# A change to a kernel

A Trainium2 kernel in raw Bass. Each change is traced through the code before it is run; then its result is given, and at the end why.

## The inputs

From the reference program:

~~~python
kernel_name = 'mk_dlrm_tower_d1_rec_r8_a581c6'
~~~

The reference program's inputs, by name, type and shape:

~~~text
r_dense_features: float32 [2048, 128]
ids: int32 [2048, 26]
tbl_0: float32 [1250, 128]
tbl_1: float32 [125000, 128]
tbl_2: float32 [12500, 128]
tbl_3: float32 [1250, 128]
tbl_4: float32 [1000, 128]
tbl_5: float32 [1250, 128]
tbl_6: float32 [1250, 128]
tbl_7: float32 [12500, 128]
tbl_8: float32 [1250, 128]
tbl_9: float32 [1000, 128]
tbl_10: float32 [1250, 128]
tbl_11: float32 [1000, 128]
tbl_12: float32 [1000, 128]
tbl_13: float32 [12500, 128]
tbl_14: float32 [1000, 128]
tbl_15: float32 [1250, 128]
tbl_16: float32 [1250, 128]
tbl_17: float32 [12500, 128]
tbl_18: float32 [12500, 128]
tbl_19: float32 [1250, 128]
tbl_20: float32 [1000, 128]
tbl_21: float32 [1000, 128]
tbl_22: float32 [1250, 128]
tbl_23: float32 [12500, 128]
tbl_24: float32 [12500, 128]
tbl_25: float32 [1000, 128]
W_top1: float32 [607, 512]
b_top1: float32 [512]
W_top2: float32 [512, 256]
b_top2: float32 [256]
W_top3: float32 [256, 1]
~~~

## The kernel

This version passes the check below.

~~~python
from contextlib import ExitStack
import concourse.bass as bass
from concourse import mybir
BATCH, DIM = 2048, 128
ROWS = (1250, 125000, 12500, 1250, 1000, 1250, 1250, 12500, 1250, 1000, 1250, 1000, 1000, 12500, 1000, 1250,
        1250, 12500, 12500, 1250, 1000, 1000, 1250, 12500, 12500, 1000)
FIELDS = len(ROWS)
SHORT = 1000
GATHERED = [f for f in range(FIELDS) if ROWS[f] != SHORT]
ONE_HOT = [f for f in range(FIELDS) if ROWS[f] == SHORT]
PARTS = 8
PART_ROWS = SHORT // PARTS
VECTORS = FIELDS + 1
TRANSPOSED = 1 + len(GATHERED)
PAIRS = VECTORS * (VECTORS - 1) // 2
DELTAS = VECTORS // 2
PAD = 32
TILE = 128
TILES = 2
CHUNK = TILES * TILE
CHUNKS = BATCH // CHUNK
QUADS = 4
GROUPS = TILE // QUADS
CHUNK_GROUPS = CHUNK // QUADS
BANK = 512
BATCH_VECTORS = BANK // TILE
BATCHES = -(-TRANSPOSED // BATCH_VECTORS)
HOT_FIELDS = BANK // CHUNK
HOT_BATCHES = -(-len(ONE_HOT) // HOT_FIELDS)
HOT_BUFFERS = 4
BANK_GROUPS = 4
STEP_GROUPS = 2 * BANK_GROUPS
STEPS = GROUPS // STEP_GROUPS
STEP_FIELDS = 2 * BANK // CHUNK
INDEX_STEPS = len(ONE_HOT) // STEP_FIELDS
HIDDEN1, HIDDEN2 = 512, 256
PAIR_TILES = 3
PAIR_ROWS = PAIRS // PAIR_TILES
KTILES = PAIR_TILES + 1
MTILES1, MTILES2 = HIDDEN1 // 128, HIDDEN2 // 128
STAGES = 4
WRAP = VECTORS + DELTAS - 1
SLOT = QUADS * CHUNK_GROUPS
SLOTS = VECTORS * WRAP + (VECTORS + 1) * (VECTORS - 1) + 1
FIRST_SLOT = VECTORS * (WRAP - DELTAS)
def batch_vectors(b):
    return range(b * BATCH_VECTORS, min((b + 1) * BATCH_VECTORS, TRANSPOSED))
def build(nc, dense, ids, tables, w1, b1, w2, b2, w3, out):
    fp32, fp32r, fp16, int32 = mybir.dt.float32, mybir.dt.float32r, mybir.dt.float16, mybir.dt.int32
    ALU, ACT = mybir.AluOpType, mybir.ActivationFunctionType
    scratch = nc.dram_tensor("scratch", (SLOTS, QUADS, CHUNK_GROUPS), fp32, kind="Internal").ap()
    with ExitStack() as ctx:
        def sb(name, shape, dt=fp32):
            return ctx.enter_context(nc.sbuf_tensor(name, shape, dt))
        def ps(name, shape):
            return ctx.enter_context(nc.psum_tensor(name, shape, fp32))
        def sem(name):
            return ctx.enter_context(nc.semaphore(name))
        identity = sb("identity", [128, 128])
        identity16 = sb("identity16", [128, 128], fp16)
        row_of_int = sb("row_of_int", [128, PARTS], int32)
        row_of = sb("row_of", [128, PARTS])
        ids_sb = sb("ids_sb", [TILE, BATCH // TILE, FIELDS], int32)
        index = [sb(f"index{t}", [TILE, FIELDS], int32) for t in range(TILES)]
        hot_ids = sb("hot_ids", [TILE, TILES, len(ONE_HOT)], fp16)
        hot_ids_all = sb("hot_ids_all", [128, len(ONE_HOT), CHUNK])
        one_hot = sb("one_hot", [PART_ROWS, HOT_BUFFERS, PARTS, CHUNK], fp32r)
        high = sb("high", [PART_ROWS, len(ONE_HOT), PARTS, DIM], fp32r)
        low = sb("low", [PART_ROWS, len(ONE_HOT), PARTS, DIM], fp32r)
        rows = [sb(f"rows{t}", [TILE, TRANSPOSED, DIM]) for t in range(TILES)]
        vectors = sb("vectors", [DIM, CHUNK, PAD])
        products = sb("products", [128, VECTORS, CHUNK_GROUPS])
        features = sb("features", [128, KTILES, CHUNK])
        w1_sb = sb("w1_sb", [128, KTILES, HIDDEN1])
        w1_again = sb("w1_again", [128, HIDDEN1])
        w2_sb = sb("w2_sb", [128, MTILES1, HIDDEN2])
        w3_sb = sb("w3_sb", [128, MTILES2])
        b1_sb = sb("b1_sb", [128, MTILES1])
        b2_sb = sb("b2_sb", [128, MTILES2])
        hidden1 = sb("hidden1", [128, MTILES1, CHUNK])
        hidden2 = sb("hidden2", [128, MTILES2, CHUNK])
        y_sb = sb("y_sb", [1, BATCH])
        stage = [sb(f"stage{n}", [128, PARTS, DIM]) for n in range(2)] + [
            x[:, :, :].rearrange("p k (h d) -> p (k h) d", d=DIM) for x in (features, hidden1)]
        moved = ps("moved", [128, 2, BANK])
        gram = ps("gram", [128, 2, 2, BANK])
        mlp = ps("mlp", [128, 2, 2, CHUNK])
        ids_loaded = sem("ids_loaded")
        dense_loaded = [sem(f"dense_loaded{t}") for t in range(TILES)]
        table_loaded = [sem(f"table_loaded{n}") for n in range(STAGES)]
        weights_loaded = sem("weights_loaded")
        constants_made = sem("constants_made")
        identity16_made = sem("identity16_made")
        index_ready = [sem(f"index_ready{t}") for t in range(TILES)]
        hot_ids_ready = sem("hot_ids_ready")
        rows_loaded = [[sem(f"rows_loaded{t}_{b}") for b in range(BATCHES)] for t in range(TILES)]
        high_made = sem("high_made")
        low_made = sem("low_made")
        rows_numbered = sem("rows_numbered")
        weights_summed = sem("weights_summed")
        dense_kept = sem("dense_kept")
        one_hot_made = sem("one_hot_made")
        batch_ready = sem("batch_ready")
        batch_kept = sem("batch_kept")
        step_ready = sem("step_ready")
        step_kept = sem("step_kept")
        scratch_written = sem("scratch_written")
        pairs_loaded = sem("pairs_loaded")
        layer_ready = sem("layer_ready")
        layer_kept = sem("layer_kept")
        out_written = sem("out_written")
        CHUNK_BATCHES = TILES * BATCHES + HOT_BATCHES
        CHUNK_STEPS = TILES * STEPS + INDEX_STEPS
        assert CHUNK_BATCHES % 2 == CHUNK_STEPS % 2 == HOT_BATCHES % 2 == INDEX_STEPS % 2 == 0
        SCRATCH_DMAS = 2 * QUADS
        WEIGHTS = 7
        LAYER = 4
        CONSTANTS = 5
        def tile_batch(t, b):
            return HOT_BATCHES + t * BATCHES + b
        def hot_batch(n):
            return HOT_BATCHES + TILES * BATCHES + n
        def tile_step(t, s, last):
            return INDEX_STEPS + t * (STEPS + (0 if last else INDEX_STEPS)) + s
        def index_step(n):
            return INDEX_STEPS + STEPS + n
        def chunks(engine, chunk):
            chunk(0, True, False)
            with engine.Fori(1, CHUNKS - 1) as c:
                chunk(c, False, False)
            chunk(CHUNKS - 1, False, True)
        block = ctx.enter_context(nc.Block())
        @block.sync
        def _(sp):
            def load_dense(at, t):
                sp.dma_start(rows[t][:, 0, :], dense[bass.ds(at, TILE), :]).then_inc(dense_loaded[t], 16)
            def load_table(n):
                sp.dma_start(stage[n % STAGES][0:PART_ROWS, :, :],
                             tables[ONE_HOT[n]].rearrange("(p k) d -> p k d", k=PARTS))\
                    .then_inc(table_loaded[n % STAGES], 16)
            sp.dma_start(ids_sb[:, :, :], ids.rearrange("(t p) f -> p t f", p=TILE)).then_inc(ids_loaded, 16)
            for n in range(STAGES):
                load_table(n)
            for t in range(TILES):
                load_dense(t * TILE, t)
            for n in range(STAGES, len(ONE_HOT)):
                sp.wait_ge(low_made, n - STAGES + 1)
                load_table(n)
            for into, source in (
                (w1_sb[0:PAIR_ROWS, 0:PAIR_TILES, :], w1[0:PAIRS, :].rearrange("(k p) n -> p k n", p=PAIR_ROWS)),
                (w1_sb[:, PAIR_TILES, :], w1[PAIRS:PAIRS + DIM, :]),
                (w1_again[:, :], w1[PAIRS + DIM:PAIRS + 2 * DIM, :]),
                (w2_sb[:, :, :], w2.rearrange("(k p) n -> p k n", p=128)),
                (w3_sb[:, :], w3),
                (b1_sb[:, :], b1),
                (b2_sb[:, :], b2),
            ):
                sp.dma_start(into, source).then_inc(weights_loaded, 16)
            def chunk(c, first, last):
                if not last:
                    for t in range(TILES):
                        at = c * CHUNK + (CHUNK + t * TILE)
                        if not first:
                            at = sp.snap(at)
                        sp.wait_ge(batch_ready, c * CHUNK_BATCHES + (tile_batch(t, 0) + 1))
                        load_dense(at, t)
                sp.wait_ge(step_kept, c * CHUNK_STEPS + (2 + tile_step(1, STEPS, last)))
                for q in range(QUADS):
                    part = slice(PAD * q, PAD * q + VECTORS)
                    for first_column, slot in ((0, VECTORS * (WRAP - VECTORS + 1)), (VECTORS - DELTAS, 0)):
                        into = bass.AP(scratch.tensor, slot * SLOT + q * CHUNK_GROUPS,
                                       [[(VECTORS + 1) * SLOT, VECTORS], [VECTORS * SLOT, VECTORS - first_column],
                                        [1, CHUNK_GROUPS]])
                        sp.dma_start(into, products[part, first_column:VECTORS, :]).then_inc(scratch_written, 16)
                sp.wait_ge(scratch_written, c * (16 * SCRATCH_DMAS) + 16 * SCRATCH_DMAS)
                sp.dma_start(features[0:PAIR_ROWS, 0:PAIR_TILES, :],
                             scratch[FIRST_SLOT:FIRST_SLOT + PAIRS, :, :]
                             .rearrange("(k p) q g -> p k (q g)", p=PAIR_ROWS)).then_inc(pairs_loaded, 16)
            chunks(sp, chunk)
            sp.wait_ge(layer_kept, LAYER * CHUNKS)
            sp.dma_start(out.rearrange("b o -> o b"), y_sb[:, :]).then_inc(out_written, 16)
            sp.wait_ge(out_written, 16)
        @block.gpsimd
        def _(pool):
            nc.gpsimd.memset(identity[:, :], 0.0).then_inc(constants_made, 1)
            nc.gpsimd.iota(row_of_int[:, :], pattern=[[1, PARTS]], base=0, channel_multiplier=PARTS)\
                .then_inc(constants_made, 1)
            nc.gpsimd.memset(vectors[:, 0:TILE, VECTORS:PAD], 0.0).then_inc(constants_made, 1)
            nc.gpsimd.memset(vectors[:, TILE:CHUNK, VECTORS:PAD], 0.0).then_inc(constants_made, 1)
            pool.wait_ge(constants_made, CONSTANTS - 1)
            nc.gpsimd.affine_select(out=identity[:, :], in_=identity[:, :], compare_op=ALU.not_equal, fill=1.0,
                                    base=0, pattern=[[-1, 128]], channel_multiplier=1).then_inc(constants_made, 1)
            def gather(t, b):
                for v in batch_vectors(b):
                    if v:
                        f = GATHERED[v - 1]
                        pool.indirect_dma_start(
                            rows[t][:, v, :], None, tables[f][:, :],
                            bass.IndirectOffsetOnAxis(ap=index[t][:, f:f + 1], axis=0),
                        ).then_inc(rows_loaded[t][b], 16)
            for t in range(TILES):
                pool.wait_ge(index_ready[t], 1)
                for b in range(BATCHES):
                    gather(t, b)
            batches = pool.alloc_register("batches")
            pool.reg_mov(batches, tile_batch(0, 0) + 1)
            with pool.Fori(1, CHUNKS) as c:
                for t in range(TILES):
                    for b in range(BATCHES):
                        count = pool.snap(batches)
                        if b == 0:
                            pool.wait_ge(index_ready[t], c + 1)
                        pool.wait_ge(batch_ready, count)
                        at_end = t == TILES - 1 and b == BATCHES - 1
                        pool.reg_add(batches, batches, 1 + (HOT_BATCHES if at_end else 0))
                        gather(t, b)
        @block.tensor
        def _(pe):
            def transpose_batch(c, t, b):
                n = tile_batch(t, b)
                batch = batch_vectors(b)
                gathers = len(batch) - (b == 0)
                pe.wait_ge(rows_loaded[t][b], c * (16 * gathers) + 16 * gathers)
                if b == 0:
                    pe.wait_ge(dense_loaded[t], c * 16 + 16)
                pe.wait_ge(batch_kept, c * CHUNK_BATCHES + (n + 1))
                for m, v in enumerate(batch):
                    last = nc.tensor.transpose(moved[:, n % 2, m * TILE:(m + 1) * TILE], rows[t][:, v, :],
                                               identity[:, :])
                last.then_inc(batch_ready, 1)
            def multiply(c, t, last_chunk):
                pe.wait_ge(batch_kept, c * CHUNK_BATCHES + (2 + tile_batch(t, BATCHES)))
                for s in range(STEPS):
                    n = tile_step(t, s, last_chunk)
                    pe.wait_ge(step_kept, c * CHUNK_STEPS + (n + 1))
                    for g in range(STEP_GROUPS):
                        at = t * TILE + (s * STEP_GROUPS + g) * QUADS
                        bank, col = divmod(g, BANK_GROUPS)
                        col *= QUADS * VECTORS
                        four = vectors[:, at:at + QUADS, :]
                        last = nc.tensor.matmul(gram[:, n % 2, bank, col:col + QUADS * VECTORS],
                                                four.rearrange("d s v -> d (s v)"), four[:, :, 0:VECTORS],
                                                start=True, stop=True)
                    last.then_inc(step_ready, 1)
            def broadcast_indices(c, n0):
                pe.wait_ge(hot_ids_ready, c + 1)
                for s in range(INDEX_STEPS):
                    n = n0 + s
                    if isinstance(c, int) and c == 0:
                        pe.wait_ge(step_kept, n + 1)
                    else:
                        pe.wait_ge(step_kept, c * CHUNK_STEPS + (n + 1 - CHUNK_STEPS))
                    for m in range(STEP_FIELDS):
                        h = s * STEP_FIELDS + m
                        bank, col = divmod(m * CHUNK, BANK)
                        for t in range(TILES):
                            last = nc.tensor.matmul(gram[:, n % 2, bank, col + t * TILE:col + (t + 1) * TILE],
                                                    hot_ids[:, t, h:h + 1].broadcast_to([TILE, 128]),
                                                    identity16[:, :], start=True, stop=True)
                    last.then_inc(step_ready, 1)
            def look_up(c, n0):
                for h in range(len(ONE_HOT)):
                    if isinstance(c, int) and c == 0:
                        kept = n0 + h // HOT_FIELDS + 1
                        pe.wait_ge(low_made, h + 1)
                    else:
                        kept = c * CHUNK_BATCHES + (n0 + h // HOT_FIELDS + 1 - CHUNK_BATCHES)
                    if h % HOT_FIELDS == 0:
                        pe.wait_ge(batch_kept, kept)
                    pe.wait_ge(one_hot_made, c * len(ONE_HOT) + (h + 1))
                    n, m = n0 + h // HOT_FIELDS, h % HOT_FIELDS
                    for part in (high, low):
                        for k in range(PARTS):
                            last = nc.tensor.matmul(moved[:, n % 2, m * CHUNK:(m + 1) * CHUNK], part[:, h, k, :],
                                                    one_hot[:, h % HOT_BUFFERS, k, :],
                                                    start=(part is high and k == 0),
                                                    stop=(part is low and k == PARTS - 1))
                    if m == HOT_FIELDS - 1:
                        last.then_inc(batch_ready, 1)
            def layers(c):
                pe.wait_ge(pairs_loaded, c * 16 + 16)
                pe.wait_ge(dense_kept, c + 1)
                for m in range(MTILES1):
                    for k in range(KTILES):
                        height = PAIR_ROWS if k < PAIR_TILES else DIM
                        last = nc.tensor.matmul(mlp[:, m // 2, m % 2, :],
                                                w1_sb[0:height, k, m * 128:(m + 1) * 128],
                                                features[0:height, k, :], start=(k == 0), stop=(k == KTILES - 1))
                    if m % 2:
                        last.then_inc(layer_ready, 1)
                pe.wait_ge(layer_kept, c * LAYER + 2)
                for m in range(MTILES2):
                    for k in range(MTILES1):
                        last = nc.tensor.matmul(mlp[:, 0, m, :], w2_sb[:, k, m * 128:(m + 1) * 128],
                                                hidden1[:, k, :], start=(k == 0), stop=(k == MTILES1 - 1))
                last.then_inc(layer_ready, 1)
                pe.wait_ge(layer_kept, c * LAYER + 3)
                for k in range(MTILES2):
                    last = nc.tensor.matmul(mlp[0:1, 1, 0, :], w3_sb[:, k:k + 1], hidden2[:, k, :],
                                            start=(k == 0), stop=(k == MTILES2 - 1))
                last.then_inc(layer_ready, 1)
            def chunk(c, first, last):
                for b in range(BATCHES):
                    transpose_batch(c, 0, b)
                multiply(c, 0, last)
                if not last:
                    broadcast_indices(c + 1, index_step(0))
                if first:
                    pe.wait_ge(weights_summed, 1)
                else:
                    layers(c - 1)
                for b in range(BATCHES):
                    transpose_batch(c, 1, b)
                multiply(c, 1, last)
                if not last:
                    look_up(c + 1, hot_batch(0))
            pe.wait_ge(identity16_made, 1)
            broadcast_indices(0, 0)
            look_up(0, 0)
            chunks(pe, chunk)
            layers(CHUNKS - 1)
        @block.vector
        def _(dve):
            def ready_index(tile, t):
                nc.vector.tensor_copy(index[t][:, :], ids_sb[:, tile, :]).then_inc(index_ready[t], 1)
            def ready_hot_ids(tiles):
                runs = []
                for h, f in enumerate(ONE_HOT):
                    if runs and ONE_HOT[runs[-1][0]] + runs[-1][1] == f:
                        runs[-1][1] += 1
                    else:
                        runs.append([h, 1])
                for h, count in runs:
                    last = nc.vector.tensor_copy(hot_ids[:, :, h:h + count],
                                                 ids_sb[:, tiles, ONE_HOT[h]:ONE_HOT[h] + count])
                last.then_inc(hot_ids_ready, 1)
            def make_one_hot(h):
                for k in range(PARTS):
                    last = nc.vector.tensor_scalar(one_hot[:, h % HOT_BUFFERS, k, :], hot_ids_all[0:PART_ROWS, h, :],
                                                   row_of[0:PART_ROWS, k:k + 1], None, ALU.is_equal)
                last.then_inc(one_hot_made, 1)
            def keep_tile(c, t):
                for b in range(BATCHES):
                    n = tile_batch(t, b)
                    batch = batch_vectors(b)
                    dve.wait_ge(batch_ready, c * CHUNK_BATCHES + (n + 1))
                    nc.vector.tensor_copy(
                        vectors[:, t * TILE:(t + 1) * TILE, batch[0]:batch[-1] + 1].rearrange("d s v -> d v s"),
                        moved[:, n % 2, 0:len(batch) * TILE].rearrange("d (v s) -> d v s", s=TILE))\
                        .then_inc(batch_kept, 1)
            def keep_hot(c, n0, j):
                n = n0 + j
                if isinstance(c, int) and c == 0:
                    dve.wait_ge(batch_ready, n + 1)
                else:
                    dve.wait_ge(batch_ready, c * CHUNK_BATCHES + (n + 1 - CHUNK_BATCHES))
                v = TRANSPOSED + j * HOT_FIELDS
                nc.vector.tensor_copy(vectors[:, :, v:v + HOT_FIELDS].rearrange("d s v -> d v s"),
                                      moved[:, n % 2, :].rearrange("d (v s) -> d v s", s=CHUNK)).then_inc(batch_kept, 1)
            def keep_lookups(c, n0):
                made = HOT_BUFFERS
                for j in range(HOT_BATCHES):
                    keep_hot(c, n0, j)
                    for _ in range(HOT_FIELDS):
                        if made < len(ONE_HOT):
                            make_one_hot(made)
                            made += 1
            def split(h):
                dve.wait_ge(high_made, h + 1)
                nc.vector.tensor_tensor(low[:, h, :, :], stage[h % STAGES][0:PART_ROWS, :, :],
                                        high[:, h, :, :].bitcast(fp32), ALU.subtract).then_inc(low_made, 1)
            dve.sem_inc(batch_kept, 2)
            dve.wait_ge(ids_loaded, 16)
            for t in range(TILES):
                ready_index(t, t)
            ready_hot_ids(slice(0, TILES))
            dve.wait_ge(constants_made, CONSTANTS)
            nc.vector.tensor_copy(row_of[:, :], row_of_int[:, :]).then_inc(rows_numbered, 1)
            nc.vector.tensor_copy(identity16[:, :], identity[:, :]).then_inc(identity16_made, 1)
            dve.wait_ge(rows_numbered, 1)
            for h in range(HOT_BUFFERS):
                split(h)
                if h % STEP_FIELDS == 0:
                    dve.wait_ge(step_kept, 2 + h // STEP_FIELDS + 1)
                make_one_hot(h)
            for h in range(HOT_BUFFERS, len(ONE_HOT)):
                split(h)
            dve.wait_ge(step_kept, 2 + INDEX_STEPS)
            keep_lookups(0, 0)
            dve.wait_ge(weights_loaded, 16 * WEIGHTS)
            nc.vector.tensor_tensor(w1_sb[:, PAIR_TILES, :], w1_sb[:, PAIR_TILES, :], w1_again[:, :], ALU.add)\
                .then_inc(weights_summed, 1)
            def chunk(c, first, last):
                if not last:
                    tile = c * TILES + TILES
                    if not first:
                        tile = dve.snap(tile)
                    ready_hot_ids(slice(tile, tile + TILES) if first else bass.ds(tile, TILES))
                keep_tile(c, 0)
                if not last:
                    ready_index(tile if first else bass.ds(tile, 1), 0)
                    dve.wait_ge(step_kept, c * CHUNK_STEPS + (2 + index_step(INDEX_STEPS)))
                    for h in range(HOT_BUFFERS):
                        make_one_hot(h)
                keep_tile(c, 1)
                if not last:
                    ready_index(tile + 1 if first else bass.ds(tile + 1, 1), 1)
                dve.wait_ge(batch_kept, c * CHUNK_BATCHES + (2 + tile_batch(1, BATCHES)))
                nc.vector.tensor_copy(features[:, PAIR_TILES, :].rearrange("d (q g) -> d q g", q=QUADS),
                                      vectors[:, :, 0].rearrange("d (g q) -> d q g", q=QUADS)).then_inc(dense_kept, 1)
                if not last:
                    keep_lookups(c + 1, hot_batch(0))
            chunks(dve, chunk)
        @block.scalar
        def _(act):
            act.sem_inc(step_kept, 2)
            def keep_indices(c, n0):
                for s in range(INDEX_STEPS):
                    n = n0 + s
                    if isinstance(c, int) and c == 0:
                        act.wait_ge(step_ready, n + 1)
                    else:
                        act.wait_ge(step_ready, c * CHUNK_STEPS + (n + 1 - CHUNK_STEPS))
                    nc.scalar.activation(
                        hot_ids_all[:, s * STEP_FIELDS:(s + 1) * STEP_FIELDS, :].rearrange("p f s -> p (f s)"),
                        gram[:, n % 2, :, :].rearrange("p b x -> p (b x)"), ACT.Copy).then_inc(step_kept, 1)
            def keep_products(c, t, last_chunk):
                for s in range(STEPS):
                    n = tile_step(t, s, last_chunk)
                    first = t * GROUPS + s * STEP_GROUPS
                    act.wait_ge(step_ready, c * CHUNK_STEPS + (n + 1))
                    for q in range(QUADS):
                        part = slice(PAD * q, PAD * (q + 1))
                        same = gram[part, n % 2, :, 0:BANK_GROUPS * QUADS * VECTORS]\
                            .rearrange("p b (g x) -> p b g x", g=BANK_GROUPS)[:, :, :, q * VECTORS:(q + 1) * VECTORS]
                        into = products[part, ::-1, first:first + STEP_GROUPS].rearrange("p j (b g) -> p b g j", b=2)
                        last = nc.scalar.activation(into, same, ACT.Copy)
                    last.then_inc(step_kept, 1)
            def keep_layers(c, at):
                for half in range(2):
                    act.wait_ge(layer_ready, c * LAYER + (half + 1))
                    for m in range(2 * half, 2 * half + 2):
                        last = nc.scalar.activation(hidden1[:, m, :], mlp[:, half, m % 2, :], ACT.Relu,
                                                    bias=b1_sb[:, m:m + 1])
                    last.then_inc(layer_kept, 1)
                act.wait_ge(layer_ready, c * LAYER + 3)
                for m in range(MTILES2):
                    last = nc.scalar.activation(hidden2[:, m, :], mlp[:, 0, m, :], ACT.Relu, bias=b2_sb[:, m:m + 1])
                last.then_inc(layer_kept, 1)
                act.wait_ge(layer_ready, c * LAYER + 4)
                nc.scalar.activation(
                    y_sb[:, bass.ds(at, CHUNK)].rearrange("o (g q) -> o q g", q=QUADS),
                    mlp[0:1, 1, 0, :].rearrange("o (q g) -> o q g", q=QUADS), ACT.Copy).then_inc(layer_kept, 1)
            def chunk(c, first, last):
                if not first:
                    act.wait_ge(scratch_written, c * (16 * SCRATCH_DMAS))
                keep_products(c, 0, last)
                if not last:
                    keep_indices(c + 1, index_step(0))
                if not first:
                    keep_layers(c - 1, c * CHUNK - CHUNK)
                keep_products(c, 1, last)
            keep_indices(0, 0)
            for h in range(len(ONE_HOT)):
                act.wait_ge(table_loaded[h % STAGES], 16 * (h // STAGES + 1))
                nc.scalar.activation(high[:, h, :, :], stage[h % STAGES][0:PART_ROWS, :, :], ACT.Copy)\
                    .then_inc(high_made, 1)
            act.wait_ge(weights_loaded, 16 * WEIGHTS)
            chunks(act, chunk)
            keep_layers(CHUNKS - 1, (CHUNKS - 1) * CHUNK)
def _w1_order():
    at = {}
    for a in range(VECTORS):
        for b in range(a + 1, VECTORS):
            at[a, b] = DIM + len(at)
    reference = [0] + [f + 1 for f in GATHERED + ONE_HOT]
    order = []
    for delta in range(DELTAS, 0, -1):
        for i in range(VECTORS):
            a, b = reference[i], reference[(i + delta) % VECTORS]
            order.append(at[min(a, b), max(a, b)])
    return order + list(range(DIM)) + list(range(DIM + PAIRS, DIM + PAIRS + DIM))
def kernel(**inputs):
    import numpy as _np
    import concourse.bacc as _bacc
    from concourse import mybir as _mybir
    from concourse.bass_utils import run_bass_kernel_spmd as _run
    nc = _bacc.Bacc("TRN2", target_bir_lowering=False, num_devices=1)
    arrays = {}
    def declare(name, a):
        arrays[f"in_{name}_dram"] = _np.ascontiguousarray(a)
        return nc.dram_tensor(f"in_{name}_dram", a.shape, _mybir.dt.from_np(a.dtype), kind="ExternalInput").ap()
    dense = declare("dense", inputs["r_dense_features"])
    ids = declare("ids", inputs["ids"])
    tables = [declare(f"tbl_{f}", inputs[f"tbl_{f}"]) for f in range(FIELDS)]
    w1 = declare("w1", _np.asarray(inputs["W_top1"])[_w1_order()])
    def columns(name):
        return declare(name, _np.asarray(inputs[name]).reshape(-1, 128).T)
    rest = [columns("b_top1"), declare("W_top2", inputs["W_top2"]), columns("b_top2"), columns("W_top3")]
    out = nc.dram_tensor("out_0_dram", (BATCH, 1), _mybir.dt.float32, kind="ExternalOutput").ap()
    build(nc, dense, ids, tables, w1, *rest, out)
    r = _run(nc, [arrays], core_ids=[0])
    return r.results[0]["out_0_dram"]
~~~

## The check

Each version is built for the chip and then run in the instruction-level simulator with its race detector on. The run must end, and the outputs must be finite and agree with the reference within bounds. A version can fail by a data race, a semaphore race, a deadlock, NaN or inf, wrong values, a read of memory that it has not written, or a refusal by the build. The simulator fills memory that was never written with NaN and refuses most reads of bytes that still belong to an earlier tile.

## Change 1, to the kernel above

~~~diff
--- before.py
+++ after.py
@@ -27,6 +27,7 @@
 BATCHES = -(-TRANSPOSED // BATCH_VECTORS)
 HOT_FIELDS = BANK // CHUNK
 HOT_BATCHES = -(-len(ONE_HOT) // HOT_FIELDS)
+LAYER = 5
 HOT_BUFFERS = 4
 BANK_GROUPS = 4
 STEP_GROUPS = 2 * BANK_GROUPS
@@ -38,6 +39,9 @@
 PAIR_ROWS = PAIRS // PAIR_TILES
 KTILES = PAIR_TILES + 1
 MTILES1, MTILES2 = HIDDEN1 // 128, HIDDEN2 // 128
+TILE0_AFTER = (1, 3, 4, 5, 6)
+IN_LAYERS = ((0,), (1,), (2,), (3,), (4,))
+IN_PRODUCTS = ((0,), (1, 2), (3, 4), ())
 STAGES = 4
 WRAP = VECTORS + DELTAS - 1
 SLOT = QUADS * CHUNK_GROUPS
@@ -102,6 +106,8 @@
         one_hot_made = sem("one_hot_made")
         batch_ready = sem("batch_ready")
         batch_kept = sem("batch_kept")
+        hot_ready = sem("hot_ready")
+        hot_kept = sem("hot_kept")
         step_ready = sem("step_ready")
         step_kept = sem("step_kept")
         scratch_written = sem("scratch_written")
@@ -109,21 +115,14 @@
         layer_ready = sem("layer_ready")
         layer_kept = sem("layer_kept")
         out_written = sem("out_written")
-        CHUNK_BATCHES = TILES * BATCHES + HOT_BATCHES
+        CHUNK_BATCHES = TILES * BATCHES
         CHUNK_STEPS = TILES * STEPS + INDEX_STEPS
         assert CHUNK_BATCHES % 2 == CHUNK_STEPS % 2 == HOT_BATCHES % 2 == INDEX_STEPS % 2 == 0
         SCRATCH_DMAS = 2 * QUADS
         WEIGHTS = 7
-        LAYER = 4
         CONSTANTS = 5
-        def tile_batch(t, b):
-            return HOT_BATCHES + t * BATCHES + b
-        def hot_batch(n):
-            return HOT_BATCHES + TILES * BATCHES + n
         def tile_step(t, s, last):
-            return INDEX_STEPS + t * (STEPS + (0 if last else INDEX_STEPS)) + s
-        def index_step(n):
-            return INDEX_STEPS + STEPS + n
+            return (1 if last else 2) * INDEX_STEPS + t * STEPS + s
         def chunks(engine, chunk):
             chunk(0, True, False)
             with engine.Fori(1, CHUNKS - 1) as c:
@@ -157,12 +156,14 @@
             ):
                 sp.dma_start(into, source).then_inc(weights_loaded, 16)
             def chunk(c, first, last):
+                if not first:
+                    sp.wait_ge(pairs_loaded, c * 16)
                 if not last:
                     for t in range(TILES):
                         at = c * CHUNK + (CHUNK + t * TILE)
                         if not first:
                             at = sp.snap(at)
-                        sp.wait_ge(batch_ready, c * CHUNK_BATCHES + (tile_batch(t, 0) + 1))
+                        sp.wait_ge(batch_ready, c * CHUNK_BATCHES + (t * BATCHES + 1))
                         load_dense(at, t)
                 sp.wait_ge(step_kept, c * CHUNK_STEPS + (2 + tile_step(1, STEPS, last)))
                 for q in range(QUADS):
@@ -172,6 +173,8 @@
                                        [[(VECTORS + 1) * SLOT, VECTORS], [VECTORS * SLOT, VECTORS - first_column],
                                         [1, CHUNK_GROUPS]])
                         sp.dma_start(into, products[part, first_column:VECTORS, :]).then_inc(scratch_written, 16)
+                if not first:
+                    sp.wait_ge(layer_ready, c * LAYER + (2 - LAYER))
                 sp.wait_ge(scratch_written, c * (16 * SCRATCH_DMAS) + 16 * SCRATCH_DMAS)
                 sp.dma_start(features[0:PAIR_ROWS, 0:PAIR_TILES, :],
                              scratch[FIRST_SLOT:FIRST_SLOT + PAIRS, :, :]
@@ -203,7 +206,7 @@
                 for b in range(BATCHES):
                     gather(t, b)
             batches = pool.alloc_register("batches")
-            pool.reg_mov(batches, tile_batch(0, 0) + 1)
+            pool.reg_mov(batches, 1)
             with pool.Fori(1, CHUNKS) as c:
                 for t in range(TILES):
                     for b in range(BATCHES):
@@ -211,13 +214,12 @@
                         if b == 0:
                             pool.wait_ge(index_ready[t], c + 1)
                         pool.wait_ge(batch_ready, count)
-                        at_end = t == TILES - 1 and b == BATCHES - 1
-                        pool.reg_add(batches, batches, 1 + (HOT_BATCHES if at_end else 0))
+                        pool.reg_add(batches, batches, 1)
                         gather(t, b)
         @block.tensor
         def _(pe):
             def transpose_batch(c, t, b):
-                n = tile_batch(t, b)
+                n = t * BATCHES + b
                 batch = batch_vectors(b)
                 gathers = len(batch) - (b == 0)
                 pe.wait_ge(rows_loaded[t][b], c * (16 * gathers) + 16 * gathers)
@@ -228,8 +230,10 @@
                     last = nc.tensor.transpose(moved[:, n % 2, m * TILE:(m + 1) * TILE], rows[t][:, v, :],
                                                identity[:, :])
                 last.then_inc(batch_ready, 1)
-            def multiply(c, t, last_chunk):
-                pe.wait_ge(batch_kept, c * CHUNK_BATCHES + (2 + tile_batch(t, BATCHES)))
+            def multiply(c, t, last_chunk, between=lambda s: None):
+                pe.wait_ge(batch_kept, c * CHUNK_BATCHES + (2 + (t + 1) * BATCHES))
+                if t == 0:
+                    pe.wait_ge(hot_kept, c * HOT_BATCHES + (2 + HOT_BATCHES))
                 for s in range(STEPS):
                     n = tile_step(t, s, last_chunk)
                     pe.wait_ge(step_kept, c * CHUNK_STEPS + (n + 1))
@@ -242,45 +246,43 @@
                                                 four.rearrange("d s v -> d (s v)"), four[:, :, 0:VECTORS],
                                                 start=True, stop=True)
                     last.then_inc(step_ready, 1)
-            def broadcast_indices(c, n0):
+                    between(s)
+            def broadcast_indices(c, step0):
                 pe.wait_ge(hot_ids_ready, c + 1)
                 for s in range(INDEX_STEPS):
-                    n = n0 + s
-                    if isinstance(c, int) and c == 0:
-                        pe.wait_ge(step_kept, n + 1)
-                    else:
-                        pe.wait_ge(step_kept, c * CHUNK_STEPS + (n + 1 - CHUNK_STEPS))
+                    n = step0 + s
+                    pe.wait_ge(step_kept, n + 1)
                     for m in range(STEP_FIELDS):
                         h = s * STEP_FIELDS + m
                         bank, col = divmod(m * CHUNK, BANK)
                         for t in range(TILES):
-                            last = nc.tensor.matmul(gram[:, n % 2, bank, col + t * TILE:col + (t + 1) * TILE],
+                            last = nc.tensor.matmul(gram[:, s % 2, bank, col + t * TILE:col + (t + 1) * TILE],
                                                     hot_ids[:, t, h:h + 1].broadcast_to([TILE, 128]),
                                                     identity16[:, :], start=True, stop=True)
                     last.then_inc(step_ready, 1)
-            def look_up(c, n0):
-                for h in range(len(ONE_HOT)):
-                    if isinstance(c, int) and c == 0:
-                        kept = n0 + h // HOT_FIELDS + 1
-                        pe.wait_ge(low_made, h + 1)
-                    else:
-                        kept = c * CHUNK_BATCHES + (n0 + h // HOT_FIELDS + 1 - CHUNK_BATCHES)
-                    if h % HOT_FIELDS == 0:
-                        pe.wait_ge(batch_kept, kept)
-                    pe.wait_ge(one_hot_made, c * len(ONE_HOT) + (h + 1))
-                    n, m = n0 + h // HOT_FIELDS, h % HOT_FIELDS
-                    for part in (high, low):
-                        for k in range(PARTS):
-                            last = nc.tensor.matmul(moved[:, n % 2, m * CHUNK:(m + 1) * CHUNK], part[:, h, k, :],
-                                                    one_hot[:, h % HOT_BUFFERS, k, :],
-                                                    start=(part is high and k == 0),
-                                                    stop=(part is low and k == PARTS - 1))
-                    if m == HOT_FIELDS - 1:
-                        last.then_inc(batch_ready, 1)
-            def layers(c):
+            def look_up(c, h, first_chunk):
+                j, m = divmod(h, HOT_FIELDS)
+                if first_chunk:
+                    pe.wait_ge(low_made, h + 1)
+                if m == 0:
+                    pe.wait_ge(hot_kept, c * HOT_BATCHES + (j + 1))
+                pe.wait_ge(one_hot_made, c * len(ONE_HOT) + (h + 1))
+                for part in (high, low):
+                    for k in range(PARTS):
+                        last = nc.tensor.matmul(mlp[:, j % 2, m, :], part[:, h, k, :],
+                                                one_hot[:, h % HOT_BUFFERS, k, :],
+                                                start=(part is high and k == 0),
+                                                stop=(part is low and k == PARTS - 1))
+                if m == HOT_FIELDS - 1:
+                    last.then_inc(hot_ready, 1)
+            def layers(c, between, lookups):
                 pe.wait_ge(pairs_loaded, c * 16 + 16)
                 pe.wait_ge(dense_kept, c + 1)
+                if lookups is None:
+                    pe.wait_ge(layer_kept, c * LAYER)
                 for m in range(MTILES1):
+                    if m % 2 == 0 and lookups is not None:
+                        pe.wait_ge(hot_kept, lookups * HOT_BATCHES + (2 + HOT_BATCHES - 1 + m // 2))
                     for k in range(KTILES):
                         height = PAIR_ROWS if k < PAIR_TILES else DIM
                         last = nc.tensor.matmul(mlp[:, m // 2, m % 2, :],
@@ -288,37 +290,44 @@
                                                 features[0:height, k, :], start=(k == 0), stop=(k == KTILES - 1))
                     if m % 2:
                         last.then_inc(layer_ready, 1)
-                pe.wait_ge(layer_kept, c * LAYER + 2)
+                    between(m)
                 for m in range(MTILES2):
                     for k in range(MTILES1):
-                        last = nc.tensor.matmul(mlp[:, 0, m, :], w2_sb[:, k, m * 128:(m + 1) * 128],
+                        if m == 0 and k % 2 == 0:
+                            pe.wait_ge(layer_kept, c * LAYER + (1 + k // 2))
+                        last = nc.tensor.matmul(mlp[:, m, 0, :], w2_sb[:, k, m * 128:(m + 1) * 128],
                                                 hidden1[:, k, :], start=(k == 0), stop=(k == MTILES1 - 1))
-                last.then_inc(layer_ready, 1)
-                pe.wait_ge(layer_kept, c * LAYER + 3)
+                    last.then_inc(layer_ready, 1)
+                between(4)
                 for k in range(MTILES2):
-                    last = nc.tensor.matmul(mlp[0:1, 1, 0, :], w3_sb[:, k:k + 1], hidden2[:, k, :],
+                    pe.wait_ge(layer_kept, c * LAYER + (3 + k))
+                    last = nc.tensor.matmul(mlp[0:1, 0, 1, :], w3_sb[:, k:k + 1], hidden2[:, k, :],
                                             start=(k == 0), stop=(k == MTILES2 - 1))
                 last.then_inc(layer_ready, 1)
             def chunk(c, first, last):
-                for b in range(BATCHES):
-                    transpose_batch(c, 0, b)
-                multiply(c, 0, last)
+                for h in range(len(ONE_HOT)):
+                    look_up(c, h, first)
+                    if h in TILE0_AFTER:
+                        transpose_batch(c, 0, TILE0_AFTER.index(h))
                 if not last:
-                    broadcast_indices(c + 1, index_step(0))
+                    broadcast_indices(c + 1, c * CHUNK_STEPS + INDEX_STEPS)
                 if first:
                     pe.wait_ge(weights_summed, 1)
+                    multiply(c, 0, last)
+                    for b in range(BATCHES):
+                        transpose_batch(c, 1, b)
+                elif not last:
+                    layers(c - 1, lambda n: [transpose_batch(c, 1, b) for b in IN_LAYERS[n]], c)
+                    multiply(c, 0, last)
                 else:
-                    layers(c - 1)
-                for b in range(BATCHES):
-                    transpose_batch(c, 1, b)
+                    multiply(c, 0, last, lambda s: [transpose_batch(c, 1, b) for b in IN_PRODUCTS[s]])
                 multiply(c, 1, last)
-                if not last:
-                    look_up(c + 1, hot_batch(0))
+                if last:
+                    layers(c - 1, lambda n: None, None)
             pe.wait_ge(identity16_made, 1)
             broadcast_indices(0, 0)
-            look_up(0, 0)
             chunks(pe, chunk)
-            layers(CHUNKS - 1)
+            layers(CHUNKS - 1, lambda n: None, None)
         @block.vector
         def _(dve):
             def ready_index(tile, t):
@@ -339,28 +348,15 @@
                     last = nc.vector.tensor_scalar(one_hot[:, h % HOT_BUFFERS, k, :], hot_ids_all[0:PART_ROWS, h, :],
                                                    row_of[0:PART_ROWS, k:k + 1], None, ALU.is_equal)
                 last.then_inc(one_hot_made, 1)
-            def keep_tile(c, t):
-                for b in range(BATCHES):
-                    n = tile_batch(t, b)
-                    batch = batch_vectors(b)
-                    dve.wait_ge(batch_ready, c * CHUNK_BATCHES + (n + 1))
-                    nc.vector.tensor_copy(
-                        vectors[:, t * TILE:(t + 1) * TILE, batch[0]:batch[-1] + 1].rearrange("d s v -> d v s"),
-                        moved[:, n % 2, 0:len(batch) * TILE].rearrange("d (v s) -> d v s", s=TILE))\
-                        .then_inc(batch_kept, 1)
-            def keep_hot(c, n0, j):
-                n = n0 + j
-                if isinstance(c, int) and c == 0:
-                    dve.wait_ge(batch_ready, n + 1)
-                else:
-                    dve.wait_ge(batch_ready, c * CHUNK_BATCHES + (n + 1 - CHUNK_BATCHES))
-                v = TRANSPOSED + j * HOT_FIELDS
-                nc.vector.tensor_copy(vectors[:, :, v:v + HOT_FIELDS].rearrange("d s v -> d v s"),
-                                      moved[:, n % 2, :].rearrange("d (v s) -> d v s", s=CHUNK)).then_inc(batch_kept, 1)
-            def keep_lookups(c, n0):
+            def keep_lookups(c, and_then):
                 made = HOT_BUFFERS
                 for j in range(HOT_BATCHES):
-                    keep_hot(c, n0, j)
+                    if j == HOT_BATCHES - 1:
+                        and_then()
+                    dve.wait_ge(hot_ready, c * HOT_BATCHES + (j + 1))
+                    v = TRANSPOSED + j * HOT_FIELDS
+                    nc.vector.tensor_copy(vectors[:, :, v:v + HOT_FIELDS].rearrange("d s v -> d v s"),
+                                          mlp[:, j % 2, :, :]).then_inc(hot_kept, 1)
                     for _ in range(HOT_FIELDS):
                         if made < len(ONE_HOT):
                             make_one_hot(made)
@@ -369,7 +365,7 @@
                 dve.wait_ge(high_made, h + 1)
                 nc.vector.tensor_tensor(low[:, h, :, :], stage[h % STAGES][0:PART_ROWS, :, :],
                                         high[:, h, :, :].bitcast(fp32), ALU.subtract).then_inc(low_made, 1)
-            dve.sem_inc(batch_kept, 2)
+            dve.sem_inc(hot_kept, 2)
             dve.wait_ge(ids_loaded, 16)
             for t in range(TILES):
                 ready_index(t, t)
@@ -386,45 +382,50 @@
             for h in range(HOT_BUFFERS, len(ONE_HOT)):
                 split(h)
             dve.wait_ge(step_kept, 2 + INDEX_STEPS)
-            keep_lookups(0, 0)
-            dve.wait_ge(weights_loaded, 16 * WEIGHTS)
-            nc.vector.tensor_tensor(w1_sb[:, PAIR_TILES, :], w1_sb[:, PAIR_TILES, :], w1_again[:, :], ALU.add)\
-                .then_inc(weights_summed, 1)
             def chunk(c, first, last):
                 if not last:
                     tile = c * TILES + TILES
                     if not first:
                         tile = dve.snap(tile)
-                    ready_hot_ids(slice(tile, tile + TILES) if first else bass.ds(tile, TILES))
-                keep_tile(c, 0)
+                    ready_hot_ids(bass.ds(tile, TILES))
+                def next_index(t):
+                    if not last:
+                        dve.wait_ge(batch_ready, c * CHUNK_BATCHES + (t + 1) * BATCHES)
+                        ready_index(bass.ds(tile + t, 1), t)
+                keep_lookups(c, lambda: next_index(0))
+                if first:
+                    dve.wait_ge(weights_loaded, 16 * WEIGHTS)
+                    nc.vector.tensor_tensor(w1_sb[:, PAIR_TILES, :], w1_sb[:, PAIR_TILES, :], w1_again[:, :],
+                                            ALU.add).then_inc(weights_summed, 1)
                 if not last:
-                    ready_index(tile if first else bass.ds(tile, 1), 0)
-                    dve.wait_ge(step_kept, c * CHUNK_STEPS + (2 + index_step(INDEX_STEPS)))
+                    dve.wait_ge(step_kept, c * CHUNK_STEPS + (2 + 2 * INDEX_STEPS))
                     for h in range(HOT_BUFFERS):
                         make_one_hot(h)
-                keep_tile(c, 1)
-                if not last:
-                    ready_index(tile + 1 if first else bass.ds(tile + 1, 1), 1)
-                dve.wait_ge(batch_kept, c * CHUNK_BATCHES + (2 + tile_batch(1, BATCHES)))
+                next_index(1)
+                if not first:
+                    dve.wait_ge(layer_ready, c * LAYER + (2 - LAYER))
+                dve.wait_ge(batch_kept, c * CHUNK_BATCHES + (2 + TILES * BATCHES))
                 nc.vector.tensor_copy(features[:, PAIR_TILES, :].rearrange("d (q g) -> d q g", q=QUADS),
                                       vectors[:, :, 0].rearrange("d (g q) -> d q g", q=QUADS)).then_inc(dense_kept, 1)
-                if not last:
-                    keep_lookups(c + 1, hot_batch(0))
             chunks(dve, chunk)
         @block.scalar
         def _(act):
+            act.sem_inc(batch_kept, 2)
             act.sem_inc(step_kept, 2)
-            def keep_indices(c, n0):
+            def keep_batch(c, t, b):
+                n = t * BATCHES + b
+                batch = batch_vectors(b)
+                act.wait_ge(batch_ready, c * CHUNK_BATCHES + (n + 1))
+                nc.scalar.activation(
+                    vectors[:, t * TILE:(t + 1) * TILE, batch[0]:batch[-1] + 1].rearrange("d s v -> d v s"),
+                    moved[:, n % 2, 0:len(batch) * TILE].rearrange("d (v s) -> d v s", s=TILE), ACT.Copy)                    .then_inc(batch_kept, 1)
+            def keep_indices(step0):
                 for s in range(INDEX_STEPS):
-                    n = n0 + s
-                    if isinstance(c, int) and c == 0:
-                        act.wait_ge(step_ready, n + 1)
-                    else:
-                        act.wait_ge(step_ready, c * CHUNK_STEPS + (n + 1 - CHUNK_STEPS))
+                    act.wait_ge(step_ready, step0 + (s + 1))
                     nc.scalar.activation(
                         hot_ids_all[:, s * STEP_FIELDS:(s + 1) * STEP_FIELDS, :].rearrange("p f s -> p (f s)"),
-                        gram[:, n % 2, :, :].rearrange("p b x -> p (b x)"), ACT.Copy).then_inc(step_kept, 1)
-            def keep_products(c, t, last_chunk):
+                        gram[:, s % 2, :, :].rearrange("p b x -> p (b x)"), ACT.Copy).then_inc(step_kept, 1)
+            def keep_products(c, t, last_chunk, between=lambda s: None):
                 for s in range(STEPS):
                     n = tile_step(t, s, last_chunk)
                     first = t * GROUPS + s * STEP_GROUPS
@@ -436,35 +437,49 @@
                         into = products[part, ::-1, first:first + STEP_GROUPS].rearrange("p j (b g) -> p b g j", b=2)
                         last = nc.scalar.activation(into, same, ACT.Copy)
                     last.then_inc(step_kept, 1)
-            def keep_layers(c, at):
+                    between(s)
+            def keep_layers(c, at, between=lambda n: None):
+                between(0)
                 for half in range(2):
                     act.wait_ge(layer_ready, c * LAYER + (half + 1))
                     for m in range(2 * half, 2 * half + 2):
                         last = nc.scalar.activation(hidden1[:, m, :], mlp[:, half, m % 2, :], ACT.Relu,
                                                     bias=b1_sb[:, m:m + 1])
                     last.then_inc(layer_kept, 1)
-                act.wait_ge(layer_ready, c * LAYER + 3)
+                    if half == 0:
+                        between(1)
+                        between(2)
+                between(3)
                 for m in range(MTILES2):
-                    last = nc.scalar.activation(hidden2[:, m, :], mlp[:, 0, m, :], ACT.Relu, bias=b2_sb[:, m:m + 1])
-                last.then_inc(layer_kept, 1)
-                act.wait_ge(layer_ready, c * LAYER + 4)
+                    act.wait_ge(layer_ready, c * LAYER + (3 + m))
+                    nc.scalar.activation(hidden2[:, m, :], mlp[:, m, 0, :], ACT.Relu, bias=b2_sb[:, m:m + 1])                        .then_inc(layer_kept, 1)
+                between(4)
+                act.wait_ge(layer_ready, c * LAYER + 5)
                 nc.scalar.activation(
                     y_sb[:, bass.ds(at, CHUNK)].rearrange("o (g q) -> o q g", q=QUADS),
-                    mlp[0:1, 1, 0, :].rearrange("o (q g) -> o q g", q=QUADS), ACT.Copy).then_inc(layer_kept, 1)
+                    mlp[0:1, 0, 1, :].rearrange("o (q g) -> o q g", q=QUADS), ACT.Copy).then_inc(layer_kept, 1)
             def chunk(c, first, last):
                 if not first:
+                    act.wait_ge(dense_kept, c)
+                for b in range(BATCHES):
+                    keep_batch(c, 0, b)
+                if not last:
+                    keep_indices(c * CHUNK_STEPS + INDEX_STEPS)
+                if not (first or last):
+                    keep_layers(c - 1, c * CHUNK - CHUNK, lambda n: [keep_batch(c, 1, b) for b in IN_LAYERS[n]])
+                if not first:
                     act.wait_ge(scratch_written, c * (16 * SCRATCH_DMAS))
-                keep_products(c, 0, last)
-                if not last:
-                    keep_indices(c + 1, index_step(0))
-                if not first:
+                keep_products(c, 0, last, lambda s: [keep_batch(c, 1, b) for b in IN_PRODUCTS[s] if last])
+                if first:
+                    for b in range(BATCHES):
+                        keep_batch(c, 1, b)
+                keep_products(c, 1, last)
+                if last:
                     keep_layers(c - 1, c * CHUNK - CHUNK)
-                keep_products(c, 1, last)
-            keep_indices(0, 0)
+            keep_indices(0)
             for h in range(len(ONE_HOT)):
                 act.wait_ge(table_loaded[h % STAGES], 16 * (h // STAGES + 1))
-                nc.scalar.activation(high[:, h, :, :], stage[h % STAGES][0:PART_ROWS, :, :], ACT.Copy)\
-                    .then_inc(high_made, 1)
+                nc.scalar.activation(high[:, h, :, :], stage[h % STAGES][0:PART_ROWS, :, :], ACT.Copy)                    .then_inc(high_made, 1)
             act.wait_ge(weights_loaded, 16 * WEIGHTS)
             chunks(act, chunk)
             keep_layers(CHUNKS - 1, (CHUNKS - 1) * CHUNK)
~~~

### Trace

1. The diff in order.
   - `LAYER` moves to module level as 5. `TILE0_AFTER`, `IN_LAYERS`, `IN_PRODUCTS` are added.
   - Semaphores `hot_ready`, `hot_kept` are added. `CHUNK_BATCHES` loses the hot batches, and `tile_step` is renumbered.
   - SP: a new `pairs_loaded` wait, new batch counts, a `layer_ready` wait before the `features` load.
   - Pool: the register starts at 1 and steps by 1.
   - PE: lookups write `mlp` instead of `moved`. Transposes are interleaved with lookups, layers and products. Layer 2 uses `mlp[:, m, 0, :]`, layer 3 uses `mlp[0:1, 0, 1, :]`.
   - DVE: hot copies read `mlp`, tile copies leave, index writes and the weight sum move.
   - ACT: takes the tile copies, and the layer order changes.

2. Constants: 8 one-hot fields, 18 gathered, TRANSPOSED 19, BATCHES 5, HOT_BATCHES 4, INDEX_STEPS 2, STEPS 4, CHUNKS 8. Hence CHUNK_BATCHES = 10 and CHUNK_STEPS = 10, so the assert holds.

3. Step numbering. Chunk 0 starts with index steps 0,1. Chunk c issues index steps 10c+2,3, tile 0 at 10c+4..7, tile 1 at 10c+8..11. Chunk 7 has tiles at 72..75 and 76..79. PE and ACT both take indices, tile 0, tile 1. `step_kept >= n + 1` with the seed 2 means step n-2 is kept. `s % 2` equals the parity of 10c+2+s, so the bank matches.

4. Batch numbering. Chunk c uses 10c..10c+9, and `moved` bank n%2 survives the chunk edge. Pool's counts run 1,2,...,10 for the first loop trip and 11.. for the next, each naming the transpose that read those rows. SP's `t * BATCHES + 1` waits for the batch holding `rows[t][:, 0, :]`. Both match.

5. Do lookups overwrite unread `mlp`? Bank j%2 is written after `hot_kept >= 4c+j+1`. With seed 2, batch j-2 has been copied. The other occupant is the layer output. In chunk c-1, ACT finishes `keep_layers(c-2)`, y included, before `keep_products(c-1, 0)`. PE's last product step waits `step_kept >= 10(c-1)+12`, which needs steps through 10(c-1)+9 kept, the last six of them (10(c-1)+4..9) later than y on ACT's strict FIFO queue. So PE reaches `look_up(c, 0)` only after y was read. This closes the reuse for chunks 2 to 7.

6. Layers onto the lookup banks. For m=0 the wait is 4c+5, so hot batches 0,1,2 are copied and bank 0 is free. For m=2 it is 4c+6, so batch 3 is copied from bank 1. In chunk 7 `multiply` waited 4c+6, and `layer_kept >= 30` covers layers 0..5; the final call waits 35.

7. Bank conflicts inside the layers. Layer 2, m=0 writes bank 0 after layer_kept 5c+1, when half 0 was read. The k=2 wait for 5c+2 comes before m=1 writes bank 1. ACT reads bank 0 for `hidden2[0]` while PE is in bank 1. Layer 3 writes bank 0 after 5c+3 while ACT may read bank 1, and k=1 waits for 5c+4. The Trainium skill's PSUM page says a first matmul clears written bits over its whole bank. Each group here finishes before another starts in its bank, and the interleaved transposes go to `moved`. No partial sum is lost.

8. `vectors` gets two writers. DVE writes v=19..26, ACT v=0..18, Pool's pads are 27..31: disjoint. ACT's chunk c write follows its own `step_ready` waits for all products of c-1, so PE has read tile 1. It also waits `dense_kept >= c`, so DVE's read of v=0 is done. DVE's hot copy waits `hot_ready`, set by a matmul after PE's multiplies; the TensorE page says matmuls complete in program order. The pad memsets reach PE through `constants_made` and `identity16_made`.

9. One-hot buffers. Fields 4,5 are made after hot_ready for j=0, fields 6,7 after j=1. Fields 0..3 of c+1 are made after j=3 and `step_kept >= 10c+6`, both index steps kept. `hot_ids_all` is rewritten only after PE's broadcast, which follows `look_up(c,7)` and its wait for one_hot_made 8c+8. `hot_ids` is rewritten after step_kept proves the former broadcast. The buffers are safe.

10. `index[t]` is rewritten at batch_ready 10c+5 or 10c+10. PE had waited `rows_loaded` for every gather of that tile, so those DMAs have landed. `bass.ds(tile + t, 1)` gives the one-row shape that the loop already used.

11. `features` and `scratch`. SP chunk c waits layer_ready 5c-3, which is layer 1 of c-1 complete: 2 at c=1, 32 at c=7. DVE waits the same before its dense write. SP's `pairs_loaded >= 16c` orders the scratch read before the next writes. `products` keeps its `scratch_written` wait on ACT before reuse.

12. Cycle in the lookups? DVE waits batch_ready 10c+5 before hot copy j=3. PE places transposes after h=1,3,4,5,6. Field 6 needs hot batch 1 kept and its one-hot, which DVE makes right after that copy, and its transpose 4 needs ACT to keep batch 2. ACT waits only for dense_kept c, set in DVE's former chunk. No cycle.

13. Cycle in middle layers? PE: m0,b0,m1,b1,m2,b2,m3,b3,layer 2,b4,layer 3. ACT: b0,half 0,b1,b2,half 1,b3,hidden2 twice,b4,y. b2 needs b0 kept, b3 needs b1, b4 needs b2, and each precedes ACT's next layer wait. Layer 3 needs hidden2, kept before ACT's b4. DVE's `next_index(1)` waits for b4's transpose, while PE needs nothing from DVE after hot_kept 4c+6 and dense_kept c. It runs on.

14. Chunk 0: ACT enters after `weights_loaded`, which depends on DVE's splits and ACT's high copies. PE broadcasts chunk 1 before waiting for `weights_summed`, and DVE sums before waiting for index steps. Chunk 7: b0 after step 0, b1,b2 after step 1, b3,b4 after step 2 on both sides. b3 needs b1, which ACT keeps after step 1. Both finish. The final `layer_kept` is 40 = 5 × 8.

15. Operands: ACT reads fp32 PSUM into fp32 SBUF, DVE reads one PSUM tensor, each lookup output is 256 columns within one bank. There are no new tensors. The staging alias on `hidden1` and `features` stays ordered by low_made through the lookups.

16. Nothing traced fails. The riskiest new access is the lookup into `mlp` over layer outputs, closed by the `step_kept` wait inside `multiply(c-1, 1)`, since those product copies follow y on ACT. The forecast is a pass, with some residue in the many transitive orders.

Verdict before the run: it passes the check (chance of passing: 88 in 100).

### Result

The version passed the check.

## Why change 1 passed

A near version failed with a data race:

~~~text
RaceCondition: Single-core race (core 0)
WRITE(vectors) without proper synchronization with prior op READ(vectors) which is DVE instruction #128, but this WRITE is only synchronized with DVE instructions through #110.
Prior Instruction I-1676 : DVE TensorCopy wait:S[batch_kept]>=12 out=[dt.float32@features_set+768:[[1024, 128], [1, 256]]] in=[dt.float32@vectors_set:[[8192, 128], [32, 4], [128, 64]]]  update:S[dense_kept]++1
Current Instruction I-1990 : ACT Activation wait:S[batch_ready]>=R[Activation_tmp_1987] out=[dt.float32@vectors_set:[[8192, 128], [1, 4], [32, 128]]] in=[dt.float32@moved_set:[[1024, 128], [1, 512]], 0, 1, 0] func=ActivationFunctionType.Copy  update:S[batch_kept]++1
~~~

From that version to this one:

~~~diff
--- before.py
+++ after.py
@@ -157,4 +157,6 @@
                 sp.dma_start(into, source).then_inc(weights_loaded, 16)
             def chunk(c, first, last):
+                if not first:
+                    sp.wait_ge(pairs_loaded, c * 16)
                 if not last:
                     for t in range(TILES):
@@ -277,4 +279,6 @@
                 pe.wait_ge(pairs_loaded, c * 16 + 16)
                 pe.wait_ge(dense_kept, c + 1)
+                if lookups is None:
+                    pe.wait_ge(layer_kept, c * LAYER)
                 for m in range(MTILES1):
                     if m % 2 == 0 and lookups is not None:
@@ -456,4 +460,6 @@
                     mlp[0:1, 0, 1, :].rearrange("o (q g) -> o q g", q=QUADS), ACT.Copy).then_inc(layer_kept, 1)
             def chunk(c, first, last):
+                if not first:
+                    act.wait_ge(dense_kept, c)
                 for b in range(BATCHES):
                     keep_batch(c, 0, b)
~~~

The weakest place is the dense vector in `vectors`. At the end of a chunk DVE copies `vectors[:, :, 0]` into `features`. In the next chunk ACT's `keep_batch(c, 0, 0)` overwrites vectors 0 to 3 of tile 0. The line `act.wait_ge(dense_kept, c)` orders the two, because that DVE copy carries `.then_inc(dense_kept, 1)`.

The near version lacks this line. Its message names exactly this pair: I-1676, the DVE copy into `features` that waits for `batch_kept` 12 (2 + 10, chunk 0), and I-1990, an ACT write of four vectors by 128 samples. ACT waits there for `batch_ready`. The transposes behind it follow `hot_kept` and `one_hot_made` counts that DVE raised before the dense copy. The message agrees: ordered through DVE #110, while the read is #128.

In the kernel before the change, `keep_tile` ran on DVE, the same engine as the dense copy, and it waited for transposes that PE issued after lookups that wait for `batch_kept` counts raised by DVE after that copy. With the first transposes now after field 1, ahead of such waits, and the tile copies on ACT, that chain is gone.

The rule comes from the message: a write on one engine needs synchronization that reaches the earlier read on another engine. The Trainium skill's architecture overview likewise says that engines run in parallel and synchronize only through semaphores. Whether the near version gives wrong numbers on a chip is not run.

The trace in hindsight. Step 8 decided it: it names DVE's read of v=0 and closes it with `dense_kept >= c`, the very pair in the message. Step 12 has one false clause, "ACT waits only for dense_kept c": each `keep_batch` also waits for `batch_ready` at 10c + n + 1. Those transposes come earlier in PE's order, so its finding of no cycle stands. Step 16 ranks the lookup into `mlp` as riskiest, whereas the near run broke at `vectors`; that is a ranking, not a wrong fact. The recounted values hold: 10 batches and 10 steps per chunk, `layer_ready` 2 at c=1 and 32 at c=7, final `layer_kept` 40. The pass settles the doubts about cycles and bank order in the simulator only.

To carry over. When copies into a reused buffer move to another engine, list every read that stayed on the old engine and find, for each, a semaphore raised by that read or by a later compute instruction or drain of its engine which the new writer waits for, directly or through a chain.
